# A change to a kernel

A Trainium2 kernel in raw Bass. Each change is traced through the code before it is run; then its result is given, and at the end why.

## The inputs

From the reference program:

~~~python
kernel_name = 'mk_hybrid_d1_jaxref_r8_5ee010'
~~~

The reference program's inputs, by name, type and shape:

~~~text
L0_attn_a_tokens: float32 [8, 256, 128]
L0_attn_a_Wq: float32 [128, 256]
L0_attn_a_Wkv: float32 [128, 1280]
L0_attn_a_Wout: float32 [1024, 128]
L0_attn_b_W: float32 [32, 128]
L0_attn_b_b: float32 [32]
L0_ffn_gate_w: float32 [32, 128]
L0_ffn_expert_gate: float32 [32, 64, 128]
L0_ffn_expert_up: float32 [32, 64, 128]
L0_ffn_expert_down: float32 [32, 128, 64]
L0_ffn_shared_gate_w: float32 [64, 128]
L0_ffn_shared_up_w: float32 [64, 128]
L0_ffn_shared_down_w: float32 [128, 64]
~~~

## The kernel

This version passes the check below. Parts that the changes do not touch are left out, as marked.

~~~python
from contextlib import ExitStack
import numpy as np
import concourse.bass as bass
from concourse import mybir
F32 = mybir.dt.float32
F32R = mybir.dt.float32r
I32 = mybir.dt.int32
ALU = mybir.AluOpType
ACT = mybir.ActivationFunctionType
AX = mybir.AxisListType
P = 128
B, L, D = 8, 256, 128
T = B * L
NT = T // P
H, DK, DV = 16, 16, 64
SLOT = 32
HG = P // SLOT
NG = H // HG
NS = B * NG
E, I, TOPK, NGRP, TOPG = 32, 64, 8, 8, 4
# ... lines 21 to 26 left out
NE = E // 2
NP = NE + 1
LAG = 4
RING = 5
PARTS = (0, 1, 2, 4, 8, 12, NE)
LN_EPS = 1e-5
# ... lines 33 to 44 stand in the diff
G0, D0, MB = 1, 5, 0
UB = (3, 4, 6)
class Sems:
    def __init__(self, ctx, nc, names):
        self.by_name = {n: ctx.enter_context(nc.semaphore(n)) for n in names.split()}
    def __call__(self, name):
        return self.by_name[name]
# ... lines 52 to 58 left out
def attention_turns(turns):
    order = [("xT", 0)]
    def coming(n, *names):
# ... lines 62 to 68 stand in the diff
        order += late(r, ("F", r, 2), ("F", r, 3))
# ... lines 70 to 76 stand in the diff
        turns.add((W0, W1, W2)[k % 3], *job)
    r, q = B - 2, B - 1
    order = [("F", r, 2), ("F", r, 3), ("nb", q), ("y", r, 0), ("nt", q), ("y", r, 1), ("ft", q)]
    order += [("F", q, g) for g in range(NG)] + [("y", q, 0), ("y", q, 1)]
    for k, job in enumerate(order):
# ... lines 82 to 98 left out
    at, last = {}, {}
# ... lines 100 to 105 left out
def after(engine, semaphore, count):
    if count <= 0:
        return
    engine.wait_ge(semaphore, count)
def hybrid_layer(nc, x_in, wa_in, wo_in, wb_in, bb_in, gw_in, wf_in, sd_in, band, wdram, out):
# ... lines 111 to 114 left out
    with ExitStack() as ctx:
        def sb(name, shape, dt=F32):
            return ctx.enter_context(nc.sbuf_tensor(name, shape, dt))
# ... lines 118 to 124 left out
        sel = sb("sel", [P, 2, P], F32R)
        Fpad = sb("Fpad", [P, 2, P])
        wout = sb("wout", [P, H * DV // P, D])
        wfh = sb("wfh", [P, WF + P], F32R)
        wfl = sb("wfl", [P, WF + P], F32R)
# ... lines 130 to 134 left out
        stats = sb("stats", [P, CT, 6])
        mv = sb("mv", [P, CT, 2])
        ve = sb("ve", [P, CT])
        rstd = sb("rstd", [P, CT])
# ... lines 139 to 155 left out
        winv = sb("winv", [P, CT])
        wsel = sb("wsel", [P, CT, E])
        comb = sb("comb", [P, CT, E])
# ... lines 159 to 167 stand in the diff
        M = Sems(ctx, nc, "m_stats m_mv m_ve m_nm m_rstd m_sh m_xn m_mx m_ls m_e m_es m_er m_w m_put m_get m_bs2")
        fin_out = ctx.enter_context(nc.semaphore("out_written"))
        def full(*job):
            bank, k = turns.at[job]
            return Z(f"full{bank}"), k
        def freed(*job):
            bank, k = turns.at[job]
            return Z(f"free{bank}"), k
        def bank_of(*job):
            return turns.at[job][0]
        def free_of(*job):
            return Z(f"free{turns.at[job][0]}")
        with ExitStack() as att:
            def ab(name, shape, dt=F32):
                return att.enter_context(nc.sbuf_tensor(name, shape, dt))
            wah = ab("wah", [P, WA], F32R)
            wal = ab("wal", [P, WA], F32R)
            xTh = ab("xTh", [P, L], F32R)
# ... lines 186 to 194 stand in the diff
            sqO = ab("sqO", [P, NG, 2 * L])
            OTs = ab("OTs", [P, NG, 2 * L])
            n2T = ab("n2T", [P, L])
            n2 = ab("n2", [P, 3, 2, 3 * H])
            nm = ab("nm", [P, 3, 2, 3 * H])
            rr = ab("rr", [P, 3, 2, 2 * H])
            vi = ab("vi", [P, 2, H])
            vc = ab("vc", [P, 2, H])
            n2o = ab("n2o", [P, 2, H])
            sr = ab("sr", [P, 2, H])
            nn = ab("nn", [P, 2, H])
            nmx = ab("nmx", [P, 2, H])
            rec = ab("rec", [P, 2, H])
            f1 = ab("f1", [P, 2, H])
            th = ab("th", [P, 2, H])
            ff = ab("ff", [P, 2, H])
            FT = ab("FT", [P, L], F32R)
# ... lines 212 to 216 left out
        wa = Osb[:, :, :, :].rearrange("p a g l -> p (a g l)")[:, 0:WA]
        with ExitStack() as rest:
            def rb(name, shape, dt=F32):
                return rest.enter_context(nc.sbuf_tensor(name, shape, dt))
# ... lines 221 to 262 left out
        def _(sp):
            sp.dma_start(X[:, 0:2 * D].rearrange("p (t d) -> p t d", d=D), x_tiles[:, 0:2, :]).then_inc(ld("in_x0"), 16)
            sp.dma_start(wa[:, 0:W_QK], wa_in[:, 0:W_QK]).then_inc(ld("in_wq"), 16)
            sp.dma_start(wa[:, W_QK:WA], wa_in[:, W_QK:WA]).then_inc(ld("in_wv"), 16)
            sp.dma_start(X[:, 2 * D:NT * D].rearrange("p (t d) -> p t d", d=D), x_tiles[:, 2:NT, :]).then_inc(ld("in_x"), 16)
            sp.dma_start(wout[:, :, :], wo_in.rearrange("(k p) d -> p k d", p=P)).then_inc(ld("in_wo"), 16)
            sp.dma_start(gw[:, :], gw_in).then_inc(ld("in_gw"), 16)
            sp.dma_start(wb[:, :], wb_in).then_inc(ld("in_wb"), 16)
            sp.dma_start(bb[:, :], bb_in.partition_broadcast(P)).then_inc(ld("in_bb"), 16)
# ... lines 272 to 285 stand in the diff
                for k in range(len(PARTS) - 1):
                    after(sp, F(f"bc{k}"), 32 * (u - 1))
                sp.dma_start(wdram[u % 2, :, :], wTs[:, :]).then_inc(F("wput"), 16)
# ... lines 289 to 295 stand in the diff
                rows = wdram[u % 2, :, :].rearrange("(s m) t -> m s t", m=2)
                for k in range(len(PARTS) - 1):
                    a, b = PARTS[k], PARTS[k + 1]
                    if u == 0 and b == NE:
                        sp.wait_ge(cs("wfl"), PIECES)
                    for m in range(2):
                        sp.dma_start(wbc[u % 2][m * I:(m + 1) * I, a:b, :],
                                     rows[m, a:b, :].partition_broadcast(I)).then_inc(F(f"bc{k}"), 16)
            def store(c):
                sp.wait_ge(*freed("fo", NC + c))
                sp.dma_start(out_tiles[:, c * CT:(c + 1) * CT, :],
                             Xt(c * CT, CT).rearrange("p (t d) -> p t d", d=D)).then_inc(fin_out, 16)
# ... lines 308 to 314 left out
            sp.wait_ge(fin_out, 16 * NC)
        @block.gpsimd
        def _(pool):
# ... lines 318 to 329 left out
                g.tensor_scalar(veA[:, :], mvA[:, :, 1], LN_EPS, None, ALU.add).then_inc(A("ve"), 1)
                pool.wait_ge(A("ve"), r + 1)
                g.tensor_tensor(rsA[:, :], veA[:, :], half[:, 1:2].to_broadcast([P, 2]), ALU.pow).then_inc(A("rstd"), 1)
# ... lines 333 to 338 left out
            def value_scales(n, t):
                pool.wait_ge(A("rr"), 2 * n + t + 1)
                after(pool, A("vp"), 2 * n)
                g.tensor_tensor(vi[:, t, :], nm[:, n % 3, t, 2 * H:3 * H], half[:, 1:2].to_broadcast([P, H]),
                                ALU.pow).then_inc(A("vi"), 1)
                pool.wait_ge(A("vi"), 2 * n + t + 1)
                g.tensor_tensor(vc[:, t, :], vi[:, t, :], rr[:, n % 3, t, H:2 * H], ALU.mult).then_inc(A("vc"), 1)
            def scale_values(n, t):
                pool.wait_ge(A("vc"), 2 * n + t + 1)
                pool.wait_ge(A("sqv"), 2 * n + t + 1)
                vt = v[:, n % 2, t, :].rearrange("p (h d) -> p h d", d=DV)
                g.tensor_tensor(vt, vt, vc[:, t, :].unsqueeze(2).to_broadcast([P, H, DV]), ALU.mult).then_inc(A("vp"), 1)
            def output_norms(q):
                pool.wait_ge(*freed("nt", q))
                g.tensor_tensor(sr[:, :, :], n2o[:, :, :], half[:, 0:1].unsqueeze(2).to_broadcast([P, 2, H]),
                                ALU.pow).then_inc(A("sr"), 1)
                pool.wait_ge(A("sr"), q + 1)
                after(pool, A("f"), q)
                g.tensor_tensor(nn[:, :, :], sr[:, :, :], rr[:, q % 3, :, 0:H], ALU.mult).then_inc(A("n"), 1)
            def last_output_norms(it):
                q = B - 1
                pool.wait_ge(*freed("nt", q))
                signal = A("sr") if it else A("sr_half")
                g.tensor_tensor(sr[:, it, :], n2o[:, it, :], half[:, 0:1].to_broadcast([P, H]), ALU.pow).then_inc(signal, 1)
            def last_output_scales():
                q = B - 1
                pool.wait_ge(A("sr_half"), 1)
# ... lines 366 to 371 stand in the diff
                g.tensor_scalar(ve[:, :], mv[:, :, 1], LN_EPS, None, ALU.add).then_inc(F("p_ve"), 1)
                g.tensor_scalar(nmean[:, :], mv[:, :, 0], -1.0, None, ALU.mult).then_inc(F("p_nm"), 1)
                pool.wait_ge(F("p_ve"), u + 1)
                g.tensor_tensor(rstd[:, :], ve[:, :], half[:, 1:2].to_broadcast([P, CT]), ALU.pow).then_inc(F("p_rstd"), 1)
                pool.wait_ge(F("p_nm"), u + 1)
                pool.wait_ge(F("p_rstd"), u + 1)
                g.tensor_tensor(shift[:, :], nmean[:, :], rstd[:, :], ALU.mult).then_inc(F("p_sh"), 1)
            def prep_low(u):
                pool.wait_ge(*freed("px", u))
                g.tensor_tensor(fxl[u % 2][:, :], x32[:, :], fxh[u % 2][:, :].bitcast(F32), ALU.subtract).then_inc(F("p_xl"), 1)
            inverse_deviation(1)
            for t in range(2):
                value_scales(0, t)
                scale_values(0, t)
            for b in range(B):
# ... lines 387 to 392 stand in the diff
                        value_scales(b + 1, t)
# ... lines 394 to 401 stand in the diff
                g.tensor_scalar(mve[:, :], mmv[:, :, 1], LN_EPS, None, ALU.add).then_inc(M("m_ve"), 1)
                g.tensor_scalar(mnmean[:, :], mmv[:, :, 0], -1.0, None, ALU.mult).then_inc(M("m_nm"), 1)
                pool.wait_ge(M("m_ve"), c + 1)
# ... lines 405 to 408 left out
            def hidden_low(u, p):
                n = pair(u, p)
                pool.wait_ge(F("hh"), n + 1)
                after(pool, F("dn"), n - RING + 1)
                g.tensor_tensor(hl[:, n % RING, :], hb[:, n % RING, :], hh[:, n % RING, :].bitcast(F32),
                                ALU.subtract).then_inc(F("hl"), 1)
# ... lines 415 to 432 left out
        def _(act):
            s = nc.scalar
            act.wait_ge(ld("in_wq"), 16)
            s.activation(wah[:, 0:W_QK], wa[:, 0:W_QK], ACT.Copy).then_inc(cs("wah"), 1)
# ... lines 437 to 443 stand in the diff
            def keep_values(n, t, k):
                act.wait_ge(*full("v", n, t, k))
                after(act, A("av"), NG * (n - 1))
                s.activation(v[:, n % 2, t, k * 512:(k + 1) * 512], PS[:, bank_of("v", n, t, k), :],
                             ACT.Copy).then_inc(free_of("v", n, t, k), 1)
            def square_values(n, t):
                act.wait_ge(*freed("v", n, t, 0))
                act.wait_ge(*freed("v", n, t, 1))
                after(act, A("n2v"), 2 * n + t)
                s.activation(sqv[:, :], v[:, n % 2, t, :], ACT.Square).then_inc(A("sqv"), 1)
            def square_pairs(n, t):
# ... lines 455 to 464 stand in the diff
                for f in range(2):
                    act.wait_ge(A("S"), 2 * i + f + 1)
                    after(act, A("a"), 2 * (i - 1) + f + 1)
                    s.activation(rl[:, f, :, :], PS[:, S0 + 2 * f:S0 + 2 * f + 2, :], ACT.Relu).then_inc(A("relu"), 1)
            def keep_output(i):
                b, g = divmod(i, NG)
                act.wait_ge(A("av"), i + 1)
                if b >= 2:
                    act.wait_ge(*freed("F", b - 2, g))
                s.activation(Osb[:, b % 2, g, :], PS[:, O0, :], ACT.Copy).then_inc(A("Oc"), 1)
                if b >= 1:
                    act.wait_ge(*full("nb", b - 1))
                s.activation(sqO[:, g, :], PS[:, O0, :], ACT.Square).then_inc(A("sqO"), 1)
            def keep_norms(q):
                act.wait_ge(*full("nb", q))
                if q:
                    act.wait_ge(*full("nt", q - 1))
                s.activation(n2T[:, :], PS[:, bank_of("nb", q), 0:L], ACT.Copy).then_inc(free_of("nb", q), 1)
            def keep_factors(q):
                act.wait_ge(*full("ft", q))
                if q:
                    act.wait_ge(*full("F", q - 1, NG - 1))
                s.activation(FT[:, :], PS[:, bank_of("ft", q), 0:L], ACT.Copy).then_inc(free_of("ft", q), 1)
            def tanh_norms(q):
# ... lines 489 to 496 stand in the diff
                    act.wait_ge(*full("px", u - 1))
                for t in tiles:
                    s.activation(xnp[:, t, :], Xt((u % NC) * CT + t), ACT.Identity, bias=shift[:, t:t + 1],
                                 scale=rstd[:, t:t + 1]).then_inc(F("p_xn"), 1)
            def prep_tokens(u):
                act.wait_ge(*full("px", u))
                after(act, F("p_xl"), u)
                if u:
                    act.wait_ge(*full("pl", u - 1))
                s.activation(x32[:, :], PS[:, bank_of("px", u), :], ACT.Copy).then_inc(F("p_x32"), 1)
                s.activation(fxh[u % 2][:, :], PS[:, bank_of("px", u), :], ACT.Copy).then_inc(free_of("px", u), 1)
            def prep_scores(u):
                act.wait_ge(*full("pl", u))
                s.activation(th0[:, :], PS[:, bank_of("pl", u), 0:CT * E], ACT.Tanh, scale=0.5).then_inc(free_of("pl", u), 1)
                act.wait_ge(*freed("pl", u))
                after(act, F("p_ms"), u)
                s.activation(sc[:, :], th0[:, :], ACT.Copy, bias=0.5, scale=0.5).then_inc(F("p_sc"), 1)
            def prep_weights(u):
                act.wait_ge(*full("pc", u))
# ... lines 516 to 527 stand in the diff
            for t in range(2):
                keep_values(0, t, 0)
                keep_values(0, t, 1)
                square_values(0, t)
            tokens_high(1)
            for b in range(B):
                n, q = b + 1, b - 1
                more, last = n < B, b == B - 1
                relu(NG * b + 1)
                if more:
# ... lines 538 to 540 left out
                if more:
# ... lines 542 to 546 left out
                relu(NG * b + 2)
                if more:
# ... lines 549 to 552 left out
                if more:
                    square_values(n, 1)
                weight_high(NG * b + 1)
                if b == B - 2:
                    prep_tokens(0)
                if last:
# ... lines 559 to 570 stand in the diff
                relu(NG * b + 4)
                if n + 1 < B:
                    tokens_high(n + 1)
# ... lines 574 to 577 left out
                if b == 0:
                    act.wait_ge(ld("in_sd"), 32)
                    s.activation(wfh[:, WSD:WSD + P], sdr[:, :], ACT.Copy).then_inc(cs("sdh"), 1)
# ... lines 581 to 584 left out
            def gate(u, p):
                n = pair(u, p)
                act.wait_ge(F("G"), n + 1)
                rows = P if p < NE else I
                after(act, F("h"), n - 1)
                s.activation(sil[0:rows, n % 2, :], PS[0:rows, G0 + n % 2, :], ACT.Silu).then_inc(F("silu"), 1)
# ... lines 591 to 680 left out
        def _(dve):
# ... lines 682 to 699 left out
            def normalise(r):
                dve.wait_ge(A("rstd"), r + 1)
                if r:
                    dve.wait_ge(*full("xT", r - 1))
                for t in range(2):
                    v_.tensor_scalar(xnA[:, t, :], Xt(2 * r + t), mvA[:, t, 0:1], rsA[:, t:t + 1],
                                     ALU.subtract, ALU.mult).then_inc(A("xn"), 1)
            def tokens_low(n):
                dve.wait_ge(A("xTh"), n + 1)
                v_.tensor_tensor(xTl[:, :], PS[:, bank_of("xT", n), 0:L], xTh[:, :].bitcast(F32),
                                 ALU.subtract).then_inc(free_of("xT", n), 1)
            def value_norms(n, t):
                dve.wait_ge(A("sqv"), 2 * n + t + 1)
                v_.tensor_reduce(n2[:, n % 3, t, 2 * H:3 * H], sqv[:, :].rearrange("p (h d) -> p h d", d=DV),
                                 AX.X, ALU.add).then_inc(A("n2v"), 1)
            def pair_norms(n, t):
                dve.wait_ge(*freed("qk", n, t))
                v_.tensor_reduce(n2[:, n % 3, t, 0:2 * H], sqqk[:, t, :].rearrange("p (h d) -> p h d", d=DK),
                                 AX.X, ALU.add).then_inc(A("n2q"), 1)
            def clear_norms(n, t):
                dve.wait_ge(A("n2v"), 2 * n + t + 1)
                dve.wait_ge(A("n2q"), 2 * n + t + 1)
# ... lines 722 to 727 stand in the diff
                for f in range(2):
                    dve.wait_ge(A("relu"), 2 * i + f + 1)
                    after(dve, A("av"), i - 1)
                    v_.scalar_tensor_tensor(aT[:, i % 2, 2 * f:2 * f + 2, :], PS[:, S0 + 2 * f:S0 + 2 * f + 2, :], 0.0,
                                            rl[:, f, :, :], ALU.max, ALU.mult).then_inc(A("a"), 1)
            def gather_norms(q):
                dve.wait_ge(*full("nt", q))
                after(dve, A("sr"), q)
                n2i = PS[:, bank_of("nt", q), 0:2 * P].rearrange("p (i c x) -> p i c x", i=2, c=NG)
                v_.tensor_copy(n2o[:, :, :].rearrange("p i (c x) -> p i c x", c=NG), n2i[:, :, :, 0:HG]).then_inc(
                    free_of("nt", q), 1)
            def output_factors(q):
# ... lines 740 to 744 left out
                v_.tensor_tensor(f1[:, :, :], rec[:, :, :], rr[:, q % 3, :, 0:H], ALU.mult).then_inc(A("f1"), 1)
# ... lines 746 to 749 left out
                if q:
                    dve.wait_ge(*full("ft", q - 1))
                by_group = ff[:, :, :].rearrange("p i (c m) -> p i c m", c=NG)
                slots = Fpad[:, :, :].rearrange("p i (c x) -> p i c x", c=NG)
                high, low = slots[:, :, :, 0:HG], slots[:, :, :, HG:2 * HG]
                v_.tensor_copy(high.bitcast(F32R), by_group).then_inc(A("fhi"), 1)
                dve.wait_ge(A("fhi"), q + 1)
                v_.tensor_tensor(low, by_group, high, ALU.subtract).then_inc(A("f"), 1)
            def scale_output(q, g):
                dve.wait_ge(*full("F", q, g))
                if q:
                    dve.wait_ge(*full("y", q - 1, 1))
                dve.wait_ge(A("Oc"), NG * q + g + 1)
                v_.tensor_tensor(OTs[:, g, :], Osb[:, q % 2, g, :], PS[:, bank_of("F", q, g), :],
                                 ALU.mult).then_inc(free_of("F", q, g), 1)
            def add_attention(q, it):
# ... lines 766 to 775 stand in the diff
                else:
                    dve.wait_ge(*freed("mo", u - NC))
                for t in range(CT):
                    v_.bn_stats(stats[:, t, :], Xt((u % NC) * CT + t)).then_inc(F("p_stats"), 1)
                after(dve, F("p_sh"), u)
                dve.wait_ge(F("p_stats"), CT * (u + 1))
                for t in range(CT):
                    v_.bn_aggr(mv[:, t, :], stats[:, t, :]).then_inc(F("p_mv"), 1)
# ... lines 784 to 812 left out
            def combine(u):
                dve.wait_ge(F("p_mr"), CT * (u + 1))
                v_.tensor_tensor(wsel[:, :, :], ms[:, :, :], mr[:, :, :], ALU.subtract).then_inc(F("p_wsel"), 1)
# ... lines 816 to 819 left out
                if u:
                    dve.wait_ge(*full("pc", u - 1))
# ... lines 822 to 824 left out
            for s in range(2):
                for par in range(2):
                    v_.memset(ind[par * DV:(par + 1) * DV, s, 2 * s + par:2 * s + par + 1], 1.0).then_inc(cs("ind"), 1)
            v_.memset(wfl[I:P, WSD:WSD + P].bitcast(F32), 0.0).then_inc(cs("sdz"), 1)
            dve.wait_ge(ld("in_x0"), 16)
            token_stats(0)
            normalise(0)
            dve.wait_ge(cs("wah"), 1)
            v_.tensor_tensor(wal[:, 0:W_QK], wa[:, 0:W_QK], wah[:, 0:W_QK].bitcast(F32), ALU.subtract).then_inc(cs("wal"), 1)
# ... lines 834 to 840 stand in the diff
            pair_norms(0, 1)
            for t in range(2):
                value_norms(0, t)
# ... lines 844 to 847 left out
            for b in range(B):
                n, q, r = b + 1, b - 1, b - 2
                more, last = n < B, b == B - 1
                if r >= 0:
                    scale_output(r, 2)
# ... lines 853 to 860 stand in the diff
                    pair_norms(n, 1)
                if n + 1 < B:
                    normalise(n + 1)
                if last:
                    group_scores(0)
                    choose_groups(0)
                    mask_scores(0)
                    choose_experts(0)
# ... lines 869 to 875 stand in the diff
                    clear_norms(n, 0)
                if b == B - 4:
                    prep_stats(0)
# ... lines 879 to 891 stand in the diff
                if b == 0:
                    dve.wait_ge(cs("sdh"), 1)
                    v_.tensor_tensor(wfl[0:I, WSD:WSD + P], sdr[0:I, :], wfh[0:I, WSD:WSD + P].bitcast(F32),
                                     ALU.subtract).then_inc(cs("sdl"), 1)
                if r >= 0:
                    add_attention(r, 1)
# ... lines 898 to 904 stand in the diff
                if p < NE:
                    bank = up_bank[u, p][0]
# ... lines 907 to 909 left out
                    part = next(k for k in range(len(PARTS) - 1) if p < PARTS[k + 1])
                    dve.wait_ge(F(f"bc{part}"), 32 * (u + 1))
                    after(dve, *low_of(n - RING))
                    v_.tensor_tensor(hb[:, n % RING, :], PS[:, bank, :], wbc[u % 2][:, p, :], ALU.mult).then_inc(F("h"), 1)
                else:
                    after(dve, *low_of(n - RING))
                    v_.tensor_tensor(hb[0:I, n % RING, :], sil[0:I, n % 2, :], PS[I:P, G0 + n % 2, :],
                                     ALU.mult).then_inc(F("h"), 1)
            def shared_low(u):
                dve.wait_ge(F("hh"), pair(u, NE) + 1)
                v_.tensor_tensor(hhs[I:P, :], hb[0:I, pair(u, NE) % RING, :], hhs[0:I, :].bitcast(F32),
                                 ALU.subtract).then_inc(F("hls"), 1)
            def add_experts(u):
                c = u % NC
                dve.wait_ge(*full("fo", u))
                v_.tensor_tensor(Xt(c * CT, CT), Xt(c * CT, CT), PS[:, bank_of("fo", u), :], ALU.add).then_inc(
# ... lines 926 to 1017 left out
        def _(pe):
            def mm(o, w, m, start, stop):
                return nc.tensor.matmul(o, w, m, start=start, stop=stop)
# ... lines 1021 to 1025 left out
            def turn(*job):
                bank, k = turns.at[job]
                filled[bank] += 1
                assert filled[bank] == k, (job, bank, k, filled[bank])
                after(pe, Z(f"free{bank}"), k - 1)
                return bank, Z(f"full{bank}")
            def transpose_tokens(n):
                pe.wait_ge(A("xn"), 2 * (n + 1))
                bank, done = turn("xT", n)
                for t in range(2):
                    last = nc.tensor.transpose(PS[:, bank, t * P:(t + 1) * P], xnA[:, t, :], ident[:, :])
                last.then_inc(done, 1)
            def by_token(n, t, w0, bank):
                cols = slice(t * P, (t + 1) * P)
                return split3(PS[:, bank, :], xTh[:, cols], xTl[:, cols], wah[:, w0:w0 + 512], wal[:, w0:w0 + 512])
            def values(n, t, k):
                bank, done = turn("v", n, t, k)
                by_token(n, t, W_V + 512 * k, bank).then_inc(done, 1)
# ... lines 1044 to 1053 stand in the diff
            def score(i):
# ... lines 1055 to 1069 stand in the diff
                after(pe, A("sqO"), i)
                for s in range(2):
                    pe.wait_ge(A("a"), 2 * i + s + 1)
                    for jt in range(2):
                        for par in range(2):
                            h = HG * g + 2 * s + par
                            last = mm(PS[par * DV:(par + 1) * DV, O0, s * L:(s + 1) * L],
                                      v[:, b % 2, jt, h * DV:(h + 1) * DV],
                                      aT[:, i % 2, 2 * s + par, jt * L:(jt + 1) * L], jt == 0, jt == 1)
                last.then_inc(A("av"), 1)
            def norms(q):
                pe.wait_ge(A("sqO"), NG * (q + 1))
                bank, done = turn("nb", q)
                for s in range(2):
                    for g in range(NG):
                        last = mm(PS[SLOT * g:SLOT * (g + 1), bank, 0:L], ind[:, s, :], sqO[:, g, s * L:(s + 1) * L],
                                  s == 0, s == 1)
                last.then_inc(done, 1)
            def transpose_norms(q):
                pe.wait_ge(*freed("nb", q))
                bank, done = turn("nt", q)
                for it in range(2):
                    last = nc.tensor.transpose(PS[:, bank, it * P:(it + 1) * P], n2T[:, it * P:(it + 1) * P], ident[:, :])
                last.then_inc(done, 1)
            def transpose_factors(q):
                pe.wait_ge(A("f"), q + 1)
                bank, done = turn("ft", q)
# ... lines 1097 to 1109 stand in the diff
                bank, done = turn("y", q, it)
                nk = H * DV // P
                for k in range(nk):
                    last = mm(PS[:, bank, 0:P], OTs[:, k // 2, (k % 2) * L + it * P:(k % 2) * L + (it + 1) * P], wout[:, k, :],
                              k == 0, k == nk - 1)
                last.then_inc(done, 1)
            def prep_transpose(u):
                pe.wait_ge(F("p_xn"), CT * (u + 1))
                bank, done = turn("px", u)
                for t in range(CT):
                    last = nc.tensor.transpose(PS[:, bank, t * P:(t + 1) * P], xnp[:, t, :], ident[:, :])
                last.then_inc(done, 1)
            def prep_logits(u):
                pe.wait_ge(F("p_x32"), u + 1)
                bank, done = turn("pl", u)
                for t in range(CT):
                    last = mm(PS[:, bank, t * E:(t + 1) * E], x32[:, t * P:(t + 1) * P], gw[:, :], True, True)
                last.then_inc(done, 1)
            def prep_combine(u):
                pe.wait_ge(F("p_comb"), u + 1)
                bank, done = turn("pc", u)
                for t in range(CT):
                    last = nc.tensor.transpose(PS[0:E, bank, t * P:(t + 1) * P], comb[:, t, :], ident[:, :])
                last.then_inc(done, 1)
            pe.wait_ge(cs("id"), 1)
# ... lines 1135 to 1142 stand in the diff
            pairs(0, 1)
            for t in range(2):
                values(0, t, 0)
# ... lines 1146 to 1148 left out
            pe.wait_ge(cs("sel"), 4)
            pe.wait_ge(ld("in_wo"), 16)
            pe.wait_ge(ld("in_gw"), 16)
            for b in range(B):
                n, q, r = b + 1, b - 1, b - 2
# ... lines 1154 to 1161 stand in the diff
                    pairs(n, 1)
                attend(NG * b)
                if more:
# ... lines 1165 to 1169 left out
                if more:
# ... lines 1171 to 1173 left out
                if more:
# ... lines 1175 to 1183 left out
                if more:
                    group(n, 0)
                    group(n, 1)
# ... lines 1187 to 1193 stand in the diff
                attend(NG * b + 3)
                if b:
                    transpose_factors(q)
                if r >= 0:
                    project(r, 1)
                if b == B - 2:
# ... lines 1200 to 1206 stand in the diff
                after(pe, F("silu"), n - 1)
                if n >= 2 and (n - 2) % NP == NE:
                    pe.wait_ge(F("h"), n - 1)
                if p == NE:
                    cols = slice(WS0, WS0 + P)
                    split3(PS[:, G0 + n % 2, :], wfh[:, cols], wfl[:, cols], xh_, xl_).then_inc(F("G"), 1)
                    return
                cols = slice(WG0 + p * P, WG0 + (p + 1) * P)
                split3(PS[:, G0 + n % 2, :], wfh[:, cols], wfl[:, cols], xh_, xl_).then_inc(F("G"), 1)
# ... lines 1216 to 1218 left out
                if u == 0 and p == 1:
                    pe.wait_ge(A("sqO"), NS)
                if bank == W0 and used is None:
                    pe.wait_ge(Z(f"free{W0}"), turns.count[W0])
                cols = slice(WU0 + p * P, WU0 + (p + 1) * P)
                split3(PS[:, bank, :], wfh[:, cols], wfl[:, cols], xh_, xl_).then_inc(F("U"), 1)
            def down(u, p):
# ... lines 1226 to 1231 left out
                if p < NE:
                    cols = slice(WD0 + p * P, WD0 + (p + 1) * P)
                    split3(PS[:, D0, :], wfh[:, cols], wfl[:, cols], hh[:, n % RING, :], hl[:, n % RING, :],
                           start=p == 0, stop=False).then_inc(F("dn"), 1)
                else:
                    cols = slice(WSD, WSD + P)
                    mm(PS[:, D0, :], wfh[:, cols], hhs[:, :], False, False)
                    mm(PS[:, D0, :], wfl[:, cols], hhs[:, :], False, True).then_inc(F("dn"), 1)
            def transpose_sum(u):
                pe.wait_ge(F("oT"), u + 1)
                bank, done = turn("fo", u)
# ... lines 1243 to 1245 left out
            def mix_transpose(c):
                pe.wait_ge(M("m_xn"), CT * (c + 1))
                bank, done = turn("mx", c)
# ... lines 1249 to 1251 left out
            def mix_logits(c):
                pe.wait_ge(*freed("mx", c))
                bank, done = turn("ml", c)
# ... lines 1255 to 1257 left out
            def mix_bands(c):
                pe.wait_ge(M("m_get"), 16 * (c + 1))
                bank, done = turn("mb", c)
# ... lines 1261 to 1263 left out
            def mix_halo(c):
                bank, done = turn("mu", c)
# ... lines 1266 to 1268 left out
            def mix_apply(c):
                pe.wait_ge(*freed("mb", c))
                pe.wait_ge(*freed("mu", c))
                bank, done = turn("mo", c)
# ... lines 1273 to 1277 left out
                last.then_inc(done, 1)
            pe.wait_ge(A("a"), 2 * NS)
            pe.wait_ge(cs("wfl"), PIECES)
            pe.wait_ge(cs("sdl"), 1)
            pe.wait_ge(cs("sdz"), 1)
            pe.wait_ge(ld("in_wb"), 16)
            for u in range(NU):
                pe.wait_ge(F("p_xl"), u + 1)
                first = u == 0
                for p in range(NP):
                    n = pair(u, p)
                    if n >= LAG and p != LAG:
                        down(*divmod(n - LAG, NP))
                    gate_up(u, p)
                    if p == LAG:
# ... lines 1293 to 1300 stand in the diff
                        if p == 2:
                            transpose_norms(B - 1)
                        if p == 3:
                            project(B - 2, 1)
                        if p == 10:
# ... lines 1306 to 1315 stand in the diff
                        mix_transpose(u - 2)
                    if u + 1 < NU:
                        if p == (3 if first else 2):
# ... lines 1319 to 1336 left out
INPUTS = ["x", "wa", "wo", "wb", "bb", "gw", "wf", "sd"]
def layout(L0_attn_a_tokens, L0_attn_a_Wq, L0_attn_a_Wkv, L0_attn_a_Wout, L0_attn_b_W, L0_attn_b_b, L0_ffn_gate_w,
           L0_ffn_expert_gate, L0_ffn_expert_up, L0_ffn_expert_down, L0_ffn_shared_gate_w, L0_ffn_shared_up_w,
           L0_ffn_shared_down_w):
    def c(a):
        return np.ascontiguousarray(a)
# ... lines 1343 to 1353 stand in the diff
    sg = np.asarray(L0_ffn_shared_gate_w).T
    su = np.asarray(L0_ffn_shared_up_w).T
    return {
        "x": c(np.asarray(L0_attn_a_tokens).reshape(T, D)),
        "wa": c(wa),
        "wo": c(np.asarray(L0_attn_a_Wout)),
        "wb": c(np.asarray(L0_attn_b_W).T),
        "bb": c(np.asarray(L0_attn_b_b)),
        "gw": c(np.asarray(L0_ffn_gate_w).T),
        "wf": c(np.concatenate([eg, eu, ed, sg, su], axis=1)),
        "sd": c(np.asarray(L0_ffn_shared_down_w).T),
    }
def kernel(**inputs):
# ... lines 1367 to 1373 left out
    wdram = nc.dram_tensor("w_dram", (2, E, CH), F32, kind="Internal").ap()
# ... lines 1375 to 1378 left out
~~~

## The check

Each version is built for the chip and then run in the instruction-level simulator with its race detector on. The run must end, and the outputs must be finite and agree with the reference within bounds. A version can fail by a data race, a semaphore race, a deadlock, NaN or inf, wrong values, a read of memory that it has not written, or a refusal by the build. The simulator fills memory that was never written with NaN and refuses most reads of bytes that still belong to an earlier tile.

## Change 1, to the kernel above

~~~diff
--- before.py
+++ after.py
@@ -33,12 +33,16 @@
 NORM_EPS = 1e-12
 BW = P + K
 QK = H * DK
-WQ_G, WK_G, W_QK, W_V = 0, NG * P, 2 * NG * P, 2 * NG * P + 2 * QK
+NQ = NG // 2 + 1
+WQ_G, WK_G = (0, 1, 4, 5), (2, 3)
+W_QK = 2 * NQ * P
+W_V = W_QK + 2 * QK
 WA = W_V + H * DV
 WG0, WU0, WD0, WS0 = 0, NE * P, 2 * NE * P, 3 * NE * P
 WF = WS0 + P
 WSD = WF
 PIECES = 32
+STAGES = 4
 PC = WF // PIECES
 S0, O0 = 0, 4
 W2, W0, W1 = 5, 6, 7
@@ -62,7 +66,7 @@
         return list(names) if n < B else []
     def late(q, *names):
         return list(names) if q >= 0 else []
-    order += [("g", 0, g) for g in range(NG)] + [("qk", 0, 0), ("qk", 0, 1)]
+    order += [("g", 0, j) for j in range(NQ)] + [("qk", 0, 0), ("qk", 0, 1)]
     order += [("v", 0, 0, 0), ("v", 0, 0, 1), ("v", 0, 1, 0), ("v", 0, 1, 1), ("xT", 1)]
     for b in range(B):
         n, q, r = b + 1, b - 1, b - 2
@@ -70,7 +74,7 @@
         order += coming(n, ("qk", n, 0), ("qk", n, 1), ("v", n, 0, 0), ("v", n, 0, 1)) + late(q, ("nb", q))
         order += coming(n, ("v", n, 1, 0)) + late(q, ("nt", q)) + coming(n, ("v", n, 1, 1))
         order += ([("px", 0)] if b == B - 2 else []) + ([("pc", 0)] if b == B - 1 else []) + late(r, ("y", r, 0))
-        order += coming(n, ("g", n, 0), ("g", n, 1), ("g", n, 2), ("g", n, 3))
+        order += coming(n, ("g", n, 0), ("g", n, 1), ("g", n, 2))
         order += coming(n + 1, ("xT", n + 1)) + late(q, ("ft", q)) + late(r, ("y", r, 1))
         order += ([("pl", 0)] if b == B - 2 else []) + late(q, ("F", q, 0), ("F", q, 1))
     for k, job in enumerate(order):
@@ -159,9 +163,9 @@
         wTs = sb("wTs", [E, CH])
         PS = ctx.enter_context(nc.psum_tensor("PS", [P, 8, 512], F32))
         Z = Sems(ctx, nc, "full0 full5 full6 full7 free0 free5 free6 free7")
-        ld = Sems(ctx, nc, "in_x0 in_x in_wv in_wq in_wo in_wf0 in_wf1 in_sd in_gw in_wb in_bb zeroed")
+        ld = Sems(ctx, nc, "in_x0 in_x in_wv in_wq in_wo in_wf0 in_wf1 in_wf2 in_wf3 in_sd in_gw in_wb in_bb zeroed")
         cs = Sems(ctx, nc, "id0 id half rid ind0 ind rm rf sel fpad zero sel1 sdz wah wal wfh wfl sdh sdl")
-        A = Sems(ctx, nc, "stats mv ve rstd xn xTh vraw sqv n2v n2q nm rr vi vc vp S relu a av Oc sqO "
+        A = Sems(ctx, nc, "stats mv ve rstd xn xTh vraw sqv n2v n2q nm rr vi vc vp qkh S relu a av Oc sqO "
                           "sr sr_half n th nmx rec f1 ff fhi f")
         F = Sems(ctx, nc, "p_stats p_mv p_ve p_nm p_rstd p_sh p_xn p_x32 p_xl p_th p_sc p_gs p_g8 p_gr p_gm p_gsel p_ms p_m8 p_mr "
                           "p_ws p_wsel p_winv p_comb wput bc0 bc1 bc2 bc3 bc4 bc5 G U silu t h hh hl hls dn oT")
@@ -186,9 +190,10 @@
             xTl = ab("xTl", [P, L], F32R)
             sqqk = ab("sqqk", [P, 2, 2 * QK])
             sqv = ab("sqv", [P, H * DV])
-            wfs = ab("wfs", [P, 2, PC])
+            wfs = ab("wfs", [P, STAGES, PC])
             v = ab("v", [P, 2, 2, H * DV])
-            qk = ab("qk", [P, NG, 2 * L])
+            qkh = ab("qkh", [P, NQ, 2 * L], F32R)
+            qkl = ab("qkl", [P, NQ, 2 * L], F32R)
             rl = ab("rl", [P, 2, 2, 2 * L])
             aT = ab("aT", [P, 2, HG, 2 * L])
             Osb = ab("Osb", [P, 2, NG, 2 * L])
@@ -272,14 +277,14 @@
             for m in range(2):
                 sp.dma_start(sdr[m * I:(m + 1) * I, :], sd_in).then_inc(ld("in_sd"), 16)
             def weight_piece(k):
-                after(sp, cs("wfl"), k - 1)
-                sp.dma_start(wfs[:, k % 2, :], wf_in[:, k * PC:(k + 1) * PC]).then_inc(ld(f"in_wf{k % 2}"), 16)
-            weight_piece(0)
-            weight_piece(1)
+                after(sp, cs("wfl"), k - STAGES + 1)
+                sp.dma_start(wfs[:, k % STAGES, :], wf_in[:, k * PC:(k + 1) * PC]).then_inc(ld(f"in_wf{k % STAGES}"), 16)
+            for k in range(STAGES):
+                weight_piece(k)
             sp.wait_ge(cs("zero"), 1)
             for t in range(NT):
                 sp.dma_start(band_rows[:, t, :], zero[:, :]).then_inc(ld("zeroed"), 16)
-            for k in range(2, PIECES):
+            for k in range(STAGES, PIECES):
                 weight_piece(k)
             def spread_weights(u):
                 sp.wait_ge(*freed("pc", u))
@@ -289,7 +294,7 @@
                 sp.wait_ge(F("wput"), 16 * (u + 1))
                 after(sp, F("h"), pair(u - 1, 0))
                 if u == 0:
-                    sp.wait_ge(*full("g", B - 1, NG - 1))
+                    sp.wait_ge(*full("g", B - 1, NQ - 1))
                     sp.wait_ge(A("n2v"), 2 * B)
                 if u == 1:
                     sp.wait_ge(*freed("y", B - 1, 1))
@@ -366,6 +371,10 @@
                 pool.wait_ge(A("sr"), q + 1)
                 after(pool, A("f"), q)
                 g.tensor_tensor(nn[:, :, :], sr[:, :, :], rr[:, q % 3, :, 0:H], ALU.mult).then_inc(A("n"), 1)
+            def weight_low(k):
+                pool.wait_ge(cs("wfh"), k + 1)
+                g.tensor_tensor(wfl[:, k * PC:(k + 1) * PC], wfs[:, k % STAGES, :], wfh[:, k * PC:(k + 1) * PC].bitcast(F32),
+                                ALU.subtract).then_inc(cs("wfl"), 1)
             def prep_deviation(u):
                 pool.wait_ge(F("p_mv"), CT * (u + 1))
                 after(pool, F("p_xn"), CT * u)
@@ -387,6 +396,8 @@
                 if b + 2 < B:
                     inverse_deviation(b + 2)
                 if b:
+                    weight_low(NG * b - 2)
+                    weight_low(NG * b - 1)
                     output_norms(b - 1)
                 if b + 1 < B:
                     for t in range(2):
@@ -394,8 +405,12 @@
                         scale_values(b + 1, t)
                 if b == B - 4:
                     prep_deviation(0)
+                weight_low(NG * b)
+                weight_low(NG * b + 1)
                 if b == B - 2:
                     prep_low(0)
+            weight_low(NS - 2)
+            weight_low(NS - 1)
             def mix_deviation(c):
                 pool.wait_ge(M("m_mv"), CT * (c + 1))
                 after(pool, M("m_xn"), CT * c)
@@ -437,7 +452,7 @@
             def tokens_high(n):
                 act.wait_ge(*full("xT", n))
                 if n:
-                    act.wait_ge(*full("g", n - 1, NG - 1))
+                    act.wait_ge(*full("g", n - 1, NQ - 1))
                 if n == 1:
                     act.wait_ge(*full("v", 0, 1, 1))
                 s.activation(xTh[:, :], PS[:, bank_of("xT", n), 0:L], ACT.Copy).then_inc(A("xTh"), 1)
@@ -455,10 +470,10 @@
                 act.wait_ge(*full("qk", n, t))
                 after(act, A("n2q"), 2 * (n - 1) + t + 1)
                 s.activation(sqqk[:, t, :], PS[:, bank_of("qk", n, t), :], ACT.Square).then_inc(free_of("qk", n, t), 1)
-            def keep_group(n, g):
-                act.wait_ge(*full("g", n, g))
-                after(act, A("S"), 2 * (NG * (n - 1) + g + 1))
-                s.activation(qk[:, g, :], PS[:, bank_of("g", n, g), :], ACT.Copy).then_inc(free_of("g", n, g), 1)
+            def group_high(n, j):
+                act.wait_ge(*full("g", n, j))
+                after(act, A("S"), 2 * (NG * (n - 1) + (2 if j == 0 else NG)))
+                s.activation(qkh[:, j, :], PS[:, bank_of("g", n, j), :], ACT.Copy).then_inc(A("qkh"), 1)
             def relu(i):
                 if i >= NS:
                     return
@@ -489,8 +504,8 @@
                 act.wait_ge(A("n"), q + 1)
                 s.activation(th[:, :, :], nn[:, :, :], ACT.Tanh).then_inc(A("th"), 1)
             def weight_high(k):
-                act.wait_ge(ld(f"in_wf{k % 2}"), 16 * (k // 2 + 1))
-                s.activation(wfh[:, k * PC:(k + 1) * PC], wfs[:, k % 2, :], ACT.Copy).then_inc(cs("wfh"), 1)
+                act.wait_ge(ld(f"in_wf{k % STAGES}"), 16 * (k // STAGES + 1))
+                s.activation(wfh[:, k * PC:(k + 1) * PC], wfs[:, k % STAGES, :], ACT.Copy).then_inc(cs("wfh"), 1)
             def prep_normalise(u, tiles=range(CT)):
                 act.wait_ge(F("p_sh"), u + 1)
                 if u:
@@ -516,12 +531,11 @@
                 after(act, F("wput"), 16 * u)
                 s.activation(wTs[:, :], PS[0:E, bank_of("pc", u), :], ACT.Copy).then_inc(free_of("pc", u), 1)
             tokens_high(0)
-            keep_group(0, 0)
-            keep_group(0, 1)
+            group_high(0, 0)
+            group_high(0, 1)
             act.wait_ge(ld("in_wv"), 16)
             s.activation(wah[:, W_QK:WA], wa[:, W_QK:WA], ACT.Copy).then_inc(cs("wah"), 1)
-            keep_group(0, 2)
-            keep_group(0, 3)
+            group_high(0, 2)
             relu(0)
             square_pairs(0, 0)
             square_pairs(0, 1)
@@ -559,12 +573,11 @@
                     prep_weights(0)
                 relu(NG * b + 3)
                 if more:
-                    keep_group(n, 0)
-                    keep_group(n, 1)
+                    group_high(n, 0)
+                    group_high(n, 1)
                 keep_output(NG * b + 2)
                 if more:
-                    keep_group(n, 2)
-                    keep_group(n, 3)
+                    group_high(n, 2)
                 if b:
                     tanh_norms(q)
                 weight_high(NG * b + 2)
@@ -722,6 +735,10 @@
                 v_.tensor_scalar(nm[:, n % 3, t, :], n2[:, n % 3, t, :], NORM_EPS * NORM_EPS, None, ALU.max).then_inc(A("nm"), 1)
                 dve.wait_ge(A("nm"), 2 * n + t + 1)
                 v_.reciprocal(rr[:, n % 3, t, :], nm[:, n % 3, t, 0:2 * H]).then_inc(A("rr"), 1)
+            def group_low(n, j):
+                dve.wait_ge(A("qkh"), NQ * n + j + 1)
+                v_.tensor_tensor(qkl[:, j, :], PS[:, bank_of("g", n, j), :], qkh[:, j, :].bitcast(F32),
+                                 ALU.subtract).then_inc(free_of("g", n, j), 1)
             def squares(i):
                 if i >= NS:
                     return
@@ -766,10 +783,6 @@
                 dve.wait_ge(*full("y", q, it))
                 v_.tensor_tensor(Xt(2 * q + it), Xt(2 * q + it), PS[:, bank_of("y", q, it), 0:P], ALU.add).then_inc(
                     free_of("y", q, it), 1)
-            def weight_low(k):
-                dve.wait_ge(cs("wfh"), k + 1)
-                v_.tensor_tensor(wfl[:, k * PC:(k + 1) * PC], wfs[:, k % 2, :], wfh[:, k * PC:(k + 1) * PC].bitcast(F32),
-                                 ALU.subtract).then_inc(cs("wfl"), 1)
             def prep_stats(u):
                 if u < NC:
                     dve.wait_ge(*freed("y", 2 * u + 1, 1))
@@ -834,7 +847,10 @@
             tokens_low(0)
             dve.wait_ge(cs("wah"), 2)
             v_.tensor_tensor(wal[:, W_QK:WA], wa[:, W_QK:WA], wah[:, W_QK:WA].bitcast(F32), ALU.subtract).then_inc(cs("wal"), 1)
+            group_low(0, 0)
+            group_low(0, 1)
             token_stats(1)
+            group_low(0, 2)
             squares(0)
             normalise(1)
             pair_norms(0, 0)
@@ -853,8 +869,6 @@
                     scale_output(r, 3)
                 if n + 1 < B:
                     token_stats(n + 1)
-                if b:
-                    weight_low(NG * b - 1)
                 squares(NG * b + 1)
                 if more:
                     pair_norms(n, 0)
@@ -869,7 +883,6 @@
                     combine(0)
                 if b:
                     gather_norms(q)
-                weight_low(NG * b)
                 squares(NG * b + 2)
                 if more:
                     value_norms(n, 0)
@@ -879,13 +892,14 @@
                 if more:
                     value_norms(n, 1)
                     clear_norms(n, 1)
-                weight_low(NG * b + 1)
                 squares(NG * b + 3)
+                if more:
+                    for j in range(NQ):
+                        group_low(n, j)
                 if r >= 0:
                     add_attention(r, 0)
                 if b:
                     output_factors(q)
-                weight_low(NG * b + 2)
                 squares(NG * b + 4)
                 if n + 1 < B:
                     tokens_low(n + 1)
@@ -898,7 +912,6 @@
                 if b:
                     scale_output(q, 0)
                     scale_output(q, 1)
-            weight_low(NS - 1)
             def hidden(u, p):
                 n = pair(u, p)
                 dve.wait_ge(F("silu"), n + 1)
@@ -1044,10 +1057,10 @@
             def pairs(n, t):
                 bank, done = turn("qk", n, t)
                 by_token(n, t, W_QK, bank).then_inc(done, 1)
-            def group(n, g):
-                bank, done = turn("g", n, g)
-                for part, w0 in enumerate((WQ_G, WK_G)):
-                    cols = slice(w0 + g * P, w0 + (g + 1) * P)
+            def group(n, j):
+                bank, done = turn("g", n, j)
+                for part in range(2):
+                    cols = slice((2 * j + part) * P, (2 * j + part + 1) * P)
                     last = split3(PS[:, bank, part * L:(part + 1) * L], wah[:, cols], wal[:, cols],
                                   xTh[:, :], xTl[:, :])
                 last.then_inc(done, 1)
@@ -1055,15 +1068,18 @@
                 if i >= NS:
                     return
                 b, g = divmod(i, NG)
-                pe.wait_ge(*freed("g", b, g))
+                jq, q0, k0 = WQ_G[g] // 2, WQ_G[g] % 2 * L, g // 2 * L
+                pe.wait_ge(*freed("g", b, jq))
+                pe.wait_ge(*freed("g", b, 1))
                 after(pe, A("a"), 2 * i)
                 for jt in range(2):
-                    for s in range(HG):
-                        rows = slice(SLOT * s, SLOT * (s + 1))
-                        last = mm(PS[:, S0 + s, jt * L:(jt + 1) * L], qk[rows, g, L + jt * P:L + (jt + 1) * P],
-                                  qk[rows, g, 0:L], True, True)
-                        if jt == 1 and s % 2 == 1:
-                            last.then_inc(A("S"), 1)
+                    for part, (k_, q_) in enumerate(((qkh, qkh), (qkl, qkh), (qkh, qkl))):
+                        for s in range(HG):
+                            rows = slice(SLOT * s, SLOT * (s + 1))
+                            last = mm(PS[:, S0 + s, jt * L:(jt + 1) * L], k_[rows, 1, k0 + jt * P:k0 + (jt + 1) * P],
+                                      q_[rows, jq, q0:q0 + L], part == 0, part == 2)
+                            if jt == 1 and part == 2 and s % 2 == 1:
+                                last.then_inc(A("S"), 1)
             def attend(i):
                 b, g = divmod(i, NG)
                 pe.wait_ge(A("vp"), 2 * (b + 1))
@@ -1097,13 +1113,16 @@
                 for it in range(2):
                     last = nc.tensor.transpose(PS[:, bank, it * P:(it + 1) * P], Fpad[:, it, :], ident[:, :])
                 last.then_inc(done, 1)
-            def spread_factors(q, g):
+            def spread_factors(q, pair_of_groups):
                 pe.wait_ge(*freed("ft", q))
-                bank, done = turn("F", q, g)
-                rows = slice(SLOT * g, SLOT * (g + 1))
+                groups = (2 * pair_of_groups, 2 * pair_of_groups + 1)
+                turns_of = [turn("F", q, g) for g in groups]
                 for s in range(2):
-                    last = mm(PS[:, bank, s * L:(s + 1) * L], sel[rows, s, :], FT[rows, :], True, True)
-                last.then_inc(done, 1)
+                    for g, (bank, done) in zip(groups, turns_of):
+                        rows = slice(SLOT * g, SLOT * (g + 1))
+                        last = mm(PS[:, bank, s * L:(s + 1) * L], sel[rows, s, :], FT[rows, :], True, True)
+                        if s == 1:
+                            last.then_inc(done, 1)
             def project(q, it):
                 for g in range(NG):
                     pe.wait_ge(*freed("F", q, g))
@@ -1135,8 +1154,8 @@
             transpose_tokens(0)
             pe.wait_ge(cs("wal"), 1)
             pe.wait_ge(*freed("xT", 0))
-            for g in range(NG):
-                group(0, g)
+            for j in range(NQ):
+                group(0, j)
             score(0)
             pe.wait_ge(cs("wal"), 2)
             pairs(0, 0)
@@ -1154,8 +1173,7 @@
                 more, last_batch = n < B, b == B - 1
                 score(NG * b + 1)
                 if r >= 0:
-                    spread_factors(r, 2)
-                    spread_factors(r, 3)
+                    spread_factors(r, 1)
                 if more:
                     pe.wait_ge(*freed("xT", n))
                     pairs(n, 0)
@@ -1187,7 +1205,6 @@
                 attend(NG * b + 2)
                 if more:
                     group(n, 2)
-                    group(n, 3)
                 score(NG * b + 4)
                 if n + 1 < B:
                     transpose_tokens(n + 1)
@@ -1200,7 +1217,6 @@
                     prep_logits(0)
                 if b:
                     spread_factors(q, 0)
-                    spread_factors(q, 1)
             def gate_up(u, p):
                 n = pair(u, p)
                 xh_, xl_ = fxh[u % 2][:, :], fxl[u % 2][:, :]
@@ -1293,8 +1309,7 @@
                         down(u, 0)
                     if first:
                         if p == 0:
-                            spread_factors(B - 2, 2)
-                            spread_factors(B - 2, 3)
+                            spread_factors(B - 2, 1)
                             norms(B - 1)
                         if p == 1:
                             project(B - 2, 0)
@@ -1306,10 +1321,8 @@
                             transpose_factors(B - 1)
                         if p == 11:
                             spread_factors(B - 1, 0)
+                        if p == 13:
                             spread_factors(B - 1, 1)
-                        if p == 13:
-                            spread_factors(B - 1, 2)
-                            spread_factors(B - 1, 3)
                         if p in (15, 16):
                             project(B - 1, p - 15)
                     if 2 <= u < NC + 2 and p == 0:
@@ -1343,11 +1356,12 @@
     wq = np.asarray(L0_attn_a_Wq)
     wkv = np.asarray(L0_attn_a_Wkv).reshape(D, H, DK + DV)
     wk, wv = wkv[:, :, :DK], wkv[:, :, DK:]
-    q_slots = np.zeros((D, H, SLOT), np.float32)
-    k_slots = np.zeros((D, H, SLOT), np.float32)
-    q_slots[:, :, :DK] = wq.reshape(D, H, DK)
-    k_slots[:, :, :DK] = wk
-    wa = np.concatenate([q_slots.reshape(D, H * SLOT), k_slots.reshape(D, H * SLOT), wq, wk.reshape(D, H * DK), wv.reshape(D, H * DV)], axis=1)
+    slots = np.zeros((2 * NQ, D, HG, 2, DK), np.float32)
+    for g in range(NG):
+        heads = slice(HG * g, HG * (g + 1))
+        slots[WQ_G[g], :, :, g % 2] = wq.reshape(D, H, DK)[:, heads]
+        slots[WK_G[g // 2], :, :, g % 2] = wk[:, heads]
+    wa = np.concatenate([slots.transpose(1, 0, 2, 3, 4).reshape(D, 2 * NQ * P), wq, wk.reshape(D, H * DK), wv.reshape(D, H * DV)], axis=1)
     eg = np.asarray(L0_ffn_expert_gate).transpose(2, 0, 1).reshape(D, E * I)
     eu = np.asarray(L0_ffn_expert_up).transpose(2, 0, 1).reshape(D, E * I)
     ed = np.asarray(L0_ffn_expert_down).reshape(NE, 2, D, I).transpose(1, 3, 0, 2).reshape(2 * I, NE * D)
~~~

### Trace

1. The diff, in order.
- Constants: `NQ` = 3, `WQ_G` = (0,1,4,5), `WK_G` = (2,3), `W_QK` 1024→768, `WA` 2560→2304, `STAGES` = 4.
- `attention_turns`: three `("g", n, j)` jobs per batch instead of four.
- Semaphores: `in_wf2`, `in_wf3` and `qkh` are new.
- SBUF: `wfs` has 4 stages; `qk` becomes `qkh` and `qkl`.
- SP: weight pieces run four deep; `spread_weights` waits on `g(B-1, NQ-1)`.
- Pool: gains `weight_low`, which DVE loses.
- ACT: `group_high` replaces `keep_group` and signals `qkh` instead of the bank's free semaphore.
- DVE: `group_low` reads the bank, writes `qkl` and increments the free semaphore.
- PE: `group(n, j)`, a three-part `score`, paired `spread_factors`.
- Host: packed slots in `wa`.

2. Host packing. Does each group meet its own heads? Tiles 0,1,4,5 hold q of groups 0 to 3 and tiles 2,3 hold k of groups 0/1 and 2/3. Group g fills half `g % 2` of each 32-row slot and its q tile is zero in the other half, so the 32-row product is the 16-element dot product. For g = 3: `jq` = 2, `q0` = 256, `k0` = 256, which is q tile 5 and k tile 3. The indices agree.

3. `score` and PSUM. For one `jt`, each of the banks S0..S0+3 gets parts 0, 1, 2 with start at part 0 and stop at part 2. Open groups lie in different banks, and `jt` = 1 starts in a bank only after `jt` = 0 has ended there. The PSUM page of the Trainium skill says `first_mm` clears bits and not data, so the finished half survives. `S` rises at s = 1 and s = 3 of the last part, twice per score, and `relu` waits for `2 * i + f + 1`. That count agrees.

4. `qkh` overwrite. `group_high(n, 0)` waits for `S` ≥ 2·(4(n−1)+2), after the two scores that use tile pair 0. j = 1 and 2 wait for all four scores. `qkl` is written after a wait on `qkh`, so it inherits this. Neither overwrite meets a live read.

5. Weight pieces. Pool runs 0,1 at b = 0; 2,3,4,5 at b = 1; ... 26..29 at b = 7; then 30,31: 32 pieces in order. `weight_piece(k)` waits for `wfl` ≥ k−3, so stage k % 4 is free. `weight_high(4)` needs piece 0 lowered, which follows `scale_values(1, 1)` on Pool at b = 0 and needs batch-1 norms made at b = 0. Some `weight_high` calls are in omitted lines; the printed ones show no cycle here. Pool touches only SBUF operands.

6. Turns of the three rotating banks. `turns.add((W0, W1, W2)[k % 3], *job)` gives job k the bank of job k−3. In the loop of `attention_turns` the printed lines are contiguous: `... + late(r, ("y", r, 0))`, then `coming(n, ("g", n, 0), ("g", n, 1), ("g", n, 2))`. For b = 2: q = 1, r = 0, n = 3; neither `px` nor `pc` is added. If y(0,0) is index m, then g(3,0) is m+1, g(3,1) is m+2 and g(3,2) is m+3. So g(3,2) has the same bank as y(0,0) and is the very next turn in it.

7. Who frees that bank? PE's `turn` does `after(pe, Z(f"free{bank}"), k - 1)`, so `group(3, 2)` waits until y(0,0) has been freed. The increment for a `y` job is the `free_of("y", q, it)` in DVE's `add_attention`. Thus PE at `group(3, 2)` needs DVE to complete `add_attention(0, 0)`.

8. Does DVE reach `add_attention(0, 0)` first? The DVE lines of trip b = 2 read:
`squares(NG * b + 3)`
`if more: for j in range(NQ): group_low(n, j)`
`if r >= 0: add_attention(r, 0)`.
So `group_low(3, 0..2)` comes before `add_attention(0, 0)` on one in-order queue. `group_low(3, 2)` does `dve.wait_ge(A("qkh"), NQ * n + j + 1)`, that is `qkh` ≥ 12.

9. Can `qkh` reach 12 otherwise? Its only printed increment is in `group_high`. Batches 0 to 2 give 9, and j = 0, 1 of batch 3 give 11. The twelfth is `group_high(3, 2)` on ACT, which begins with `act.wait_ge(*full("g", n, j))`. That count is raised at the end of PE's `group(3, 2)`, because `last.then_inc(done, 1)` stands after the matmuls.

10. The ring: PE `group(3, 2)` waits on DVE `add_attention(0, 0)`; DVE stands before it at `group_low(3, 2)`, waiting on ACT `group_high(3, 2)`; ACT waits on PE `group(3, 2)`. Could another increment satisfy the free wait? Each turn contributes one free increment in its bank, and `freed` counts with the same k as `full`; an earlier user cannot supply y(0,0)'s count. Could PE issue g(3,2) before y(0,0)? The assertion `filled[bank] == k` forbids that order in one bank.

11. Why earlier trips do not stop. At b = 0 and b = 1, r is negative, so no `y` job precedes the `g` jobs. At b = 0 the three jobs before `g(1, ·)` are v(1,0,1), v(1,1,0), v(1,1,1), freed by ACT. At b = 1 they are v(2,1,0), nt(0), v(2,1,1); `nt` is freed by `gather_norms`, which DVE runs before `squares(NG * b + 2)` and so before `group_low`. In the old code ACT's `keep_group` freed the `g` banks and DVE did not wait on `g`, so `add_attention(r, 0)` could always run. The move into DVE ahead of it closes the loop at b = 2.

12. Remaining places. In `spread_factors` the two row tiles write different banks, as needed. `wfs` growth and the two q/k buffers add 1568 + 4096 bytes per partition and `wah`/`wal` lose 2048, a net 3616; the total cannot be formed from the printed declarations. How `rest` lies over the attention buffers is in omitted lines.

13. Forecast: the ring of step 10 involves only printed lines and fixed queue orders, so it holds on every schedule, at the third batch trip, before any output is stored. PE, ACT and DVE stop for ever. No race or wrong value is shown to come sooner, so a deadlock is expected.

Verdict before the run: it deadlocks (chance of passing: 3 in 100).

### Result

The version deadlocked.

~~~text
DeadlockException: Deadlock detected!
simulate(): machine quiescent with 22 timeline(s) still parked — deadlock:
  core 0 I-104: parked on SemWait { wait: SyncWait { sync_type: semaphore, id: 138, ant_name: Some("wfl"), wait_mode: sem_ge_imm, wait_value: Some(11), wait_reg: None }, receive_overhead_ns: 0 }
  core 0 I-1388: parked on SemWait { wait: SyncWait { sync_type: semaphore, id: 103, ant_name: Some("full7"), wait_mode: sem_ge_imm, wait_value: Some(17), wait_reg: None }, receive_overhead_ns: 4 }
  core 0 I-3226: parked on SemWait { wait: SyncWait { sync_type: semaphore, id: 156, ant_name: Some("qkh"), wait_mode: sem_ge_imm, wait_value: Some(12), wait_reg: None }, receive_overhead_ns: 7 }
  core 0 I-446: parked on SemWait { wait: SyncWait { sync_type: semaphore, id: 142, ant_name: Some("mv"), wait_mode: sem_ge_imm, wait_value: Some(12), wait_reg: None }, receive_overhead_ns: 8 }
  core 0 I-5898: parked on SemWait { wait: SyncWait { sync_type: semaphore, id: 107, ant_name: Some("free7"), wait_mode: sem_ge_imm, wait_value: Some(16), wait_reg: None }, receive_overhead_ns: 29 }
[cut]
~~~

## Trying a fix

Step 10 found this ring. Line I-5898 is PE at free7 ≥ 16, I-1388 is ACT at full7 ≥ 17, I-3226 is DVE at qkh ≥ 12. One repair is to free y(0,0)'s bank before DVE waits for g(3,2); add_attention(r, 0) therefore moves ahead of the group_low loop.

~~~diff
--- before.py
+++ after.py
@@ -894,9 +894,9 @@
                     clear_norms(n, 1)
                 squares(NG * b + 3)
+                if r >= 0:
+                    add_attention(r, 0)
                 if more:
                     for j in range(NQ):
                         group_low(n, j)
-                if r >= 0:
-                    add_attention(r, 0)
                 if b:
                     output_factors(q)
~~~

The add needs only y(r,0), whose four F factors are scaled earlier on DVE, so it can free the bank before g(n,2) is due. No count or size changes. The risk lies in faults that the stop at b = 2 hid: the overlay of the later buffers, and the paired turns of spread_factors in the expert phase, whose bank assignment is in omitted lines. These leave a moderate doubt. Chance of passing: 82 in 100.

The patched version passed the check.

The pass confirms that the moved `add_attention(r, 0)` breaks the ring, and shows no second fault behind it; the patched version was not run on a chip. The patch cures the fault and keeps the whole change. `group_low(n, 0)` and `group_low(n, 1)` now also stand behind the add, though the ring needs that only of `group_low(n, 2)`, which could have been moved behind the add alone. The wait for y(r,0) holds neither of them back: PE must issue y(r,0) before g(n,2) in their shared bank, and only `attend(NG * b + 2)` stands between `group(n, 1)` and `group(n, 2)`, so y(r,0) is also issued before g(n,0).

## Why change 1 failed

The rule is in the code's `turn`: a job in a rotating bank waits for the free of the job one rotation earlier, so the engine that owes that free may not first wait on the new job. Before the change ACT freed the `g` banks in `keep_group`, and DVE had no such wait.

A chip would hang too: the semaphores form a cycle, and the Trainium skill's page on hangs lists an unsatisfiable set of waits as a cause.

The trace in hindsight. The forecast was right. Steps 6 to 10 decided it, and they hold. Step 5 left possible cycles in omitted `weight_high` calls open, and step 12 left the space total and the `rest` overlay open. The run got past the build, and the patched version keeps the Pool pieces and the buffers and passes, so those doubts are settled for this check. The trace named no second fault, and the run of the patched version shows none.

To carry over. When freeing a rotating bank moves to another engine, list the job one rotation earlier in that bank for each trip, and check that the engine freeing it does not first wait, in its own queue, on the new job, either directly or through another engine, as DVE did here through `qkh`.
